# A change to a kernel

A Trainium2 kernel in raw Bass. Each change is traced through the code before it is run; then its result is given, and at the end why.

## The inputs

The reference program's inputs, by name, type and shape:

~~~text
x: float32 [2, 1024, 256]
ctx_1024: float32 [2, 154, 256]
L0_xattn_Wq: float32 [256, 256]
L0_xattn_b_q: float32 [256]
L0_xattn_Wk: float32 [256, 256]
L0_xattn_b_k: float32 [256]
L0_xattn_Wv: float32 [256, 256]
L0_xattn_b_v: float32 [256]
L0_xattn_Wo: float32 [256, 256]
L0_xattn_b_o: float32 [256]
L0_ffn_fast_b: float32 [16, 16]
L0_ffn_w_fc: float32 [1024, 256]
L0_ffn_w_proj: float32 [256, 1024]
L0_ffn_u: float32 [1024, 16]
L0_ffn_v: float32 [16, 256]
L0_ffn_gate: float32 []
L1_xattn_wq_w: float32 [256, 256]
L1_xattn_wk_w: float32 [256, 256]
L1_xattn_wv_w: float32 [256, 256]
L1_xattn_dense_w: float32 [256, 256]
L1_xattn_wq_b: float32 [256]
L1_xattn_wk_b: float32 [256]
L1_xattn_wv_b: float32 [256]
L1_xattn_dense_b: float32 [256]
L1_ffn_w_queries: float32 [256, 256]
L1_ffn_keys: float32 [4, 128, 2, 32]
L1_ffn_down_embed: float32 [4096, 256]
L1_ffn_up_embed: float32 [4096, 256]
L1_ffn_w_gate: float32 [512, 256]
L1_ffn_w_up: float32 [512, 256]
L1_ffn_w_down: float32 [256, 512]
L2_xattn_Wq: float32 [256, 256]
L2_xattn_Wk: float32 [256, 256]
L2_xattn_Wv: float32 [256, 256]
L2_xattn_Wo: float32 [256, 256]
L2_ffn_gate_weight: float32 [8, 256]
L2_ffn_w_gate: float32 [8, 128, 256]
L2_ffn_w_up: float32 [8, 128, 256]
L2_ffn_w_down: float32 [8, 256, 128]
L2_ffn_ws_gate: float32 [256, 256]
L2_ffn_ws_up: float32 [256, 256]
L2_ffn_ws_down: float32 [256, 256]
L3_xattn_Wq: float32 [256, 256]
L3_xattn_bq: float32 [256]
L3_xattn_Wk: float32 [256, 256]
L3_xattn_bk: float32 [256]
L3_xattn_Wv: float32 [256, 256]
L3_xattn_bv: float32 [256]
L3_xattn_Wo: float32 [256, 256]
L3_xattn_bo: float32 [256]
L3_ffn_Wg: float32 [256, 8]
L3_ffn_We: float32 [8, 256, 256]
L3_ffn_be: float32 [8, 256]
~~~

## The kernel

This version passes the check below. Parts that the changes do not touch are left out, as marked.

~~~python
from contextlib import ExitStack
from itertools import groupby
import concourse.bass as bass
import numpy as np
from concourse import mybir
FP, BF, U32 = mybir.dt.float32, mybir.dt.bfloat16, mybir.dt.uint32
ALU, ACT, AX = mybir.AluOpType, mybir.ActivationFunctionType, mybir.AxisListType
P = 128
B, T, D = 2, 1024, 256
S = 154
H, DH = 16, 16
KT = D // P
NCH, CH = 4, 512
TI = CH // P
SR = S - P
SP_ = 160
G4 = 4
EPS = 1e-5
HID0, RANK = 1024, 16
NKEY, TOPK, PH, NEXP1, INTER = 128, 8, 4, 4096, 512
E2, M2 = 8, 10
E3 = 8
U = SP_ // 16
EXT = T + SP_
TOPC = 6
RING, GRP = 20, 4
SLOTS = RING // GRP
NG = PH * TOPK // GRP
UNITS = TI * NG
ROWS1 = TI * PH
BANDS, PAR = 4, 2
SWAP = [lane ^ 1 for lane in range(32)]
MAX_UNITS = [(i, g) for i in range(TI) for g in range(2)]
NU = len(MAX_UNITS)
ATTN_PACK = dict(wk=KT * D, wv=KT * D, bk=2, bv=D, wq=KT * D, bq=2, wo=KT * D, bo=D)
CORR_PACK = ATTN_PACK
FFN0_PACK = dict(fc=8 * D, proj=2 * HID0, ut=HID0, v=D, fbt=RANK, gate=1)
FFN1_PACK = dict(wq=KT * D, keys=2 * 512, wg=KT * INTER, wu=KT * INTER, wd=4 * D)
FFN2_PACK = dict(gu=M2 * KT * 2 * P, down=M2 * D, gate=KT * E2)
FFN3_PACK = dict(we=KT * E3 * D, wo=2 * KT * D, gate=KT * E3, be=D)
HALF = P // 2
CONST_PACK = dict(ident=P, mask8=8, padrow=1, parity=PAR, iota8=8, selh=2 * 32, valid=SP_)
LATE_PACK = dict(iota=T, ctxr=KT * B * SP_)
F2_EARLY = 6 * KT * 2 * P
def columns(pack):
    at, out = 0, {}
    for name, n in pack.items():
        out[name] = slice(at, at + n)
        at += n
    return out, at
A_ORDER = ((0, 0), (0, 1), (1, 0), (1, 1), (0, 2), (0, 3), (1, 2), (1, 3), (2, 0), (2, 1), (2, 2), (2, 3))
POS = {chunk: k for k, chunk in enumerate(A_ORDER)}
KV_AFTER = {1: (1, 0), 5: (1, 1), 7: (2, 0), 9: (2, 1)}
RUNS = [[k for k, _ in run] for _, run in groupby(enumerate(A_ORDER), lambda at: at[1][0])]
PIECES = [A_ORDER[run[0]][0] for run in RUNS] + [3]
PIECE_AT = [n for n, run in enumerate(RUNS) for _ in run]
# ... lines 57 to 71 stand in the diff
TERN_STEPS = (4, 8, 2)
def plan():
    todo, shared, fronts, same = {}, [], [], {}
    def add(engine, item, dur, *first, land=0.0):
        dur = DUR[engine].get(item[0], dur) if engine in DUR else dur
        if (engine, item[0]) == ("PE", "y2") and item[2] == 8:
            dur *= 1.8
        first = [f if f[0] in todo else (f, SIGNAL) for f in first if f]
        if item[0] not in ("ld", "in"):
            if (engine, item[0]) in same:
                n = same[engine, item[0]]
                first.append((n, -todo[n][2]))
            same[engine, item[0]] = (engine, item)
        assert all(f in todo for f, _ in first), (item, first)
        todo[engine, item] = (dur, first, land)
        return engine, item
    banks, parts, small = [None], [None], [None, None]
    use = dict(xa=None, xta=None, xtf=None, x1=None)
    for n, t in dict(ctx=9.0, kv=12.0, const=13.0, x0=15.0, q=17.0, x=24.0, f0=33.0, o=36.0, f1=48.0).items():
        add("SP", ("in", n), 0.1, land=t)
    ld = {(n, 0): ("SP", ("in", n)) for n in ("kv", "q", "o")}
    def load(what, n, land, *first):
        ld[what, n] = add("SP", ("ld", what, n), 0.1, *first, land=land)
    def kv(layer, b):
        item = (layer, b)
        shared.append(("kv",) + item)
        old = (layer - 1, 2 * b + 1) if layer else None
        k1 = add("PE", ("kv",) + item, 3.6, ld["kv", layer], ("SP", ("in", "ctx")), ("SP", ("in", "const")), banks[0])
        k2 = add("ACT", ("kv",) + item, 0.9, k1, parts[0])
        k3 = add("DVE", ("kv",) + item, 7.5 if layer == 2 else 5.0, k2, old and ("PE", ("w",) + old + (G4 - 1,)),
                 ld["rope", 0 if b == 0 else 2] if layer == 2 else None)
        banks[0] = parts[0] = k3
        return k3
    def front(tgt, layer, c, *ready):
        item, f = (tgt, layer, c), len(fronts)
        fronts.append(item)
        shared.append(("X",) + item)
        n1 = add("DVE", ("N1",) + item, 2.7, small[f % 2], *ready)
        n2 = add("ACT", ("N2",) + item, 0.8, n1)
        n3 = add("DVE", ("N3",) + item, 1.3, n2)
        if (tgt, layer) == ("f", 1):
            free = ("DVE", ("mu", UNITS * (c - 1) - 1)) if c >= 2 else None
        else:
            free = use["xa"]
        n4 = add("ACT", ("N4",) + item, 2.4, n3, free, use["x1"])
        small[f % 2] = n4
        xt = "xta" if tgt in ("a", "q") or (tgt, c % 2) == ("z", 1) else "xtf"
        x1 = add("PE", ("X",) + item, 1.3, n4, banks[0], ("SP", ("in", "const")), use[xt])
        use["x1"] = x1
        if (tgt, layer) != ("f", 1):
            use["xa"] = x1
        x2 = add("ACT", ("X",) + item, 1.25, x1)
        banks[0] = x2
        return x2
    def queries(layer, c, xt, k):
        item = (layer, c)
        shared.append(("Q",) + item)
        q1 = add("PE", ("Q",) + item, 3.6, xt, ld["q", PIECE_AT[k]])
        use["xta"] = q1
        old = k >= 2 and ("PE", ("r",) + A_ORDER[k - 2] + (1,))
        if layer < 2:
            banks[0] = add("ACT", ("Q",) + item, 1.3, q1, old)
        else:
            banks[0] = add("DVE", ("Q",) + item, 5.0, q1, old, ld["rope", c])
        return banks[0]
    def attention(layer, c, k, keys_in, queries_in):
        def pe(kind, dur, *at_and_first, n=()):
            return add("PE", (kind, layer, c) + n, dur, *at_and_first)
        def on(engine, kind, *n):
            return engine, (kind, layer, c) + n
        before = A_ORDER[k - 1] if k else None
        for u in range(NU):
            p = pe("p1", 0.8, *((on("DVE", "p1", u - 1),) if u else
                                 (queries_in, keys_in, before and ("DVE", ("y",) + before + (TI - 1,)))), n=(u,))
            top = add("DVE", ("p1", layer, c, u), 1.5, p)
        p = pe("mt", 0.9, top)
        last = add("ACT", ("mt", layer, c), 0.6, p)
        for g in range(2):
            for par in range(PAR):
                p = pe("s", 1.6, last, g and on("ACT", "w", 0), g and on("ACT", "w", 1), n=(g, par))
# ... lines 152 to 164 left out
        if layer < 2:
            bias = add("POOL", ("bo", layer, c), 3.0, (("ACT", ("N4", "a", layer, c)), BIAS_LATER), ld["o", PIECE_AT[k]])
# ... lines 167 to 172 left out
    def ffn0(c, xt, prev):
        for m in range(8):
            p = add("PE", ("h0", c, m), 1.7, xt, *prev, c == 0 and ("ACT", ("tern", 3, 7)), m > 1 and ("ACT", ("h0", c, m - 2)),
                    m and ("PE", ("h0", c, m - 1)))
            sq = add("ACT", ("h0", c, m), 1.3, p)
        use["xtf"] = p
        for i in range(TI):
            p = add("PE", ("y0", c, i), 3.2, sq, i > 1 and ("DVE", ("y0", c, i - 2)), i and ("PE", ("y0", c, i - 1)))
            out = add("DVE", ("y0", c, i), 0.43, p)
        return (out,)
    def ffn1(c, xt, prev):
        p = add("PE", ("q1", c), 3.3, xt, ("SP", ("in", "f1")), *prev)
        done = add("ACT", ("q1", c), 1.25, p)
        def similar(i, *first):
            return add("DVE", ("sm1", c, i), 5.3, add("PE", ("sm1", c, i), 0.8, *first))
        def gates(m, *first):
            g = add("PE", ("gu1", c, m), 3.4, *first)
            a = add("ACT", ("gu1", c, m), 0.9, g)
            return g, add("DVE", ("gu1", c, m), 0.7, a)
# ... lines 192 to 196 left out
        for part in range(4):
            t = add("DVE", ("ix1", c, part), (4.4, 3.6, 3.6, 1.9)[part], a, c >= 2 and ("DVE", ("ga", UNITS * (c - 1) - 1)))
# ... lines 199 to 203 left out
        for i in range(TI):
            p = add("PE", ("y1", c, i), 1.7, done, i > 1 and ("DVE", ("y1", c, i - 2)), i and ("PE", ("y1", c, i - 1)))
            out = add("DVE", ("y1", c, i), 0.43, p)
            outs.append(out)
        for g in range(UNITS * c, UNITS * (c + 1)):
            first, back, last = g % NG == 0, g - SLOTS, g % NG == NG - 1
            i = g // NG % TI
            f = add("POOL", ("gf", g), 4.0, t, back >= 0 and ("POOL", ("ad", back)), back >= 0 and ("DVE", ("ad", back)),
                    land=LAND)
            m = add("DVE", ("mu", g), 1.3, f, g and ("DVE", ("mu", g - 1)))
            a = add("ACT", ("th", g), 2.5, m, g >= 4 and ("DVE", ("ew", g - 4)))
            e = add("DVE", ("ew", g), 0.45, a, g >= 4 and ("ACT", ("sc", g - 4)))
            s = add("ACT", ("sc", g), 0.5, e)
            add("DVE", ("ad", g), 1.65, e, outs[i], g and ("DVE", ("ad", g - 1)))
            p = add("POOL", ("ad", g), 0.8, s, g and ("POOL", ("ad", g - 1)), first and g and ("DVE", ("ga", g - 1)))
            if last:
                add("DVE", ("ga", g), 0.45, p, ("DVE", ("ad", g)))
        return out, t
    def ffn2(c, xt, prev):
        p = add("PE", ("lg2", c), 1.3, xt, ld["f2a", 0], *prev)
        s = add("ACT", ("lg2", c), 0.6, p)
        route = add("DVE", ("lg2", c), 5.5, s)
        free, done, behind = s, [], 2 if c == LAST else 1
        def down(r, *first):
# ... lines 228 to 232 left out
            p = add("PE", ("y2", c, e), 3.4 if e == 8 else 1.8, done[r + 1], *first)
            out = add("DVE", ("y2", c, e), 2.0, p, route)
# ... lines 235 to 237 left out
        for q, m in enumerate(GUS):
            p = add("PE", ("gu2", c, m), 3.4, free, m >= 6 and ld["f2b", 0], (p, 0.0))
            s = add("ACT", ("gu2", c, m), 0.62, p)
            done.append(add("DVE", ("gu2", c, m), 0.7, s, c == LAST and q >= 7 and ("PE", ("y2", c, OUTS[max(q - 8, 0)]))))
# ... lines 242 to 247 left out
        use["xtf"] = ("PE", ("gu2", c, 7))
        return (out,)
    ring_free = ("DVE", ("ga", UNITS * NCH - 1))
    def kv3():
        shared.append(("K3",))
        p = add("PE", ("K3",), 5.2, ld["kv", 3], banks[0])
        k = banks[0] = add("ACT", ("K3",), 1.6, p, ring_free)
        shared.append(("V3",))
        p = add("PE", ("V3",), 5.2, ld["late", 0], banks[0])
        v = banks[0] = add("ACT", ("V3",), 1.4, p, ring_free)
        stored = add("SP", ("vw",), 0.4, v, land=2.2)
        return k, add("SP", ("vr",), 1.6, (stored, 0.0), land=4.0)
    def queries3(c, space):
        xt = front("q", 3, c, x_ready[3, c])
        shared.append(("Q3", c))
        p = add("PE", ("q3", c), 3.7, xt, ld["q", len(PIECES) - 1], banks[0])
        use["xta"] = p
        banks[0] = add("ACT", ("q3", c), 1.6, p, space)
        return banks[0]
    kv_in = {(0, 0): kv(0, 0)}
    xt = front("a", 0, 0, ("SP", ("in", "x0")))
    q_in = queries(0, 0, xt, 0)
    kv_in[0, 1] = kv(0, 1)
    load("kv", 1, 5.0, ("DVE", ("kv", 0, 1)))
# ... lines 272 to 285 left out
    for k, (layer, c) in enumerate(A_ORDER):
        a_out = attention(layer, c, k, kv_in[layer, c // 2], q_in)
        if k in KV_AFTER:
            kl, kb = KV_AFTER[k]
            kv_in[kl, kb] = kv(kl, kb)
            if kb:
                load("kv", kl + 1, 5.0, kv_in[kl, kb])
# ... lines 293 to 295 left out
        if k + 1 < len(A_ORDER):
# ... lines 297 to 302 left out
            if nl == 2 and n_c < NCH - 1:
                load("rope", n_c + 1, 6.0, ("DVE", ("Q", 2, n_c)))
# ... lines 305 to 311 left out
        x_ready[layer + 1, c] = ("DVE", ("ga", UNITS * (c + 1) - 1)) if layer == 1 else prev[0]
# ... lines 313 to 315 left out
        if (layer, c) == (1, NCH - 1):
            load("f2b", 0, 18.0, prev[0])
            load("late", 0, 15.0, ("DVE", ("ga", UNITS * NCH - 1)))
# ... lines 319 to 321 left out
    def correlate(b, keys, queries_in, values):
        for g in range(2):
            p = add("PE", ("co", b, g), 8.7, keys, banks_free, *queries_in)
            a = add("ACT", ("co", b, g), 1.1, p, attn_free, b and ("SP", ("rr", b - 1)))
            stored = add("SP", ("cw", b, g), 0.4, a, land=2.5)
        turned = add("SP", ("cr", b), 0.2, (stored, 0.0), values, land=3.5)
        p = add("PE", ("tp", b), 1.6, turned, a)
        t = add("DVE", ("tp", b), 4.0, p)
        a = add("ACT", ("tp", b), 0.3, t)
# ... lines 331 to 334 left out
    def rolled(b, rolls, values):
        for g in range(2):
            p = add("PE", ("o3", b, g), 8.7, rolls, values)
            a = add("ACT", ("o3", b, g), 1.2, p, ("DVE", ("vs3", 1)), b and ("PE", ("y3", b - 1, TI - 1)))
        bias = add("POOL", ("bo3", b), 6.0, ("ACT", ("N4", "q", 3, 2 * b + 1)), ld["o", len(PIECES) - 1])
        for i in range(TI):
            p = add("PE", ("y3", b, i), 2.4, a, ld["f3", 0], i > 1 and ("DVE", ("y3", b, i - 2)))
            out = add("DVE", ("y3", b, i), 0.95, p, bias)
        return out
    def ffn3(c, xt, prev):
        p = add("PE", ("lg3", c), 1.3, xt, ld["f3", 0], *prev)
        t = add("DVE", ("l3", c), 1.2, p, c and ("DVE", ("lg3", c - 1)))
        a = add("ACT", ("lg3", c), 0.5, t)
        gates = add("DVE", ("lg3", c), 7.0, a, c > 1 and ("DVE", ("u3", c - 2, 4 * TI - 1)))
        n, out = Z_BANKS[c // 2], []
        for y in range(4 * TI):
            p = add("PE", ("u3", c, y), 1.95, (p, 0.0), y >= n and out[y - n], c < 2 and y == 1 and t)
            out.append(add("DVE", ("u3", c, y), 1.1, p, gates))
        use["xta" if c % 2 else "xtf"] = p
        return gates, out[-1]
    def bias3(c, gates):
        shared.append(("Z3", c))
        g = add("PE", ("gt3", c), 0.6, gates, banks[0])
        a = add("ACT", ("gt3", c), 0.7, g)
        g = add("PE", ("be3", c), 1.4, a)
        banks[0] = add("DVE", ("be3", c), 2.0, g, c and ("DVE", ("u3", c - 1, 4 * TI - 1)))
        return banks[0]
    keys = [add("DVE", ("ks3", b), 3.0, keys0, attn_free if b else ring_free) for b in range(B)]
    values = [add("DVE", ("vs3", 0), 3.0, values_in)]
    rolls = correlate(0, keys[0], queries_in[:2], values[0])
    values.append(add("DVE", ("vs3", 1), 3.0, values_in, ("PE", ("co", 0, 1))))
# ... lines 366 to 376 left out
    rank, after = {}, {n: [] for n in todo}
# ... lines 378 to 383 left out
    order = {e: [] for e in ("PE", "ACT", "DVE", "POOL", "SP")}
# ... lines 385 to 399 left out
def build(nc, io):
# ... lines 401 to 407 left out
    with ctx:
# ... lines 409 to 442 left out
        dots, thalf, ew = (sb(s, [P, 4, GRP]) for s in ("dots", "thalf", "ew"))
# ... lines 444 to 467 left out
        for name, n in dict(keysm=PAR * 2 * B * SP_, keyr=2 * B * 2 * 32, va=4 * 512, queries=2 * 2 * CH, qsw=CH, kts=2 * SP_,
                            ksw=2 * SP_, m4=TI * P, mt=CH // 2, sel=8 * P // 2, selr=2 * 64 // 2, prest=2 * CH).items():
# ... lines 470 to 480 left out
        mt = places["mt"].bitcast(BF)
# ... lines 482 to 485 left out
        def vrest(b):
            at = VA_AT + 1024 + b * 512
            return bufB[:, at:at + 512].rearrange("p (g n) -> p g n", g=G4)
# ... lines 489 to 498 left out
        fr_var, fr_std, fr_sc, fr_xn, fr_tp, fr_ev = (
            sem(s) for s in ("fr_var", "fr_std", "fr_sc", "fr_xn", "fr_tp", "fr_ev"))
        kv_k, kv_kt, kv_v, kv_vc, kv_z, kv_p = (sem(s) for s in ("kv_k", "kv_kt", "kv_v", "kv_vc", "kv_z", "kv_p"))
# ... lines 502 to 548 left out
        class Own:
            def __init__(self, eng, s):
                self.eng, self.s, self.n = eng, s, 0
            def mark(self, ins):
                self.n += 1
                ins.then_inc(self.s, 1)
            def wait(self):
                self.eng.wait_ge(self.s, self.n)
            def link(self, ins):
                self.mark(ins)
                self.wait()
# ... lines 560 to 575 left out
        q1 = bf(0, 1024).rearrange("p (g n) -> p g n", g=2)
# ... lines 577 to 608 left out
        be3 = rest3[:, 1024 + KT * E3:1024 + KT * E3 + D]
# ... lines 610 to 637 left out
        def _(eng):
            mm = eng.matmul
            def shared_banks(item):
                before = user_before(item, ("kv", "X", "Q", "Y2", "K3", "V3", "Q3", "Z3"))
# ... lines 642 to 646 left out
                if before[0] == "K3":
                    eng.wait_ge(k3_kt, 2 * B)
                    return
                if before[0] == "V3":
# ... lines 651 to 658 left out
                if before[0] == "X":
                    eng.wait_ge(fr_ev, KT * (front_of[before[1:]] + 1))
                elif before[0] == "kv":
# ... lines 662 to 666 left out
            def transposes(tgt, layer, c):
                f = front_of[tgt, layer, c]
                eng.wait_ge(ld_const, 16)
                shared_banks(("X", tgt, layer, c))
# ... lines 671 to 676 left out
            def project(layer, c):
                shared_banks(("Q", layer, c))
# ... lines 679 to 684 left out
            def kv(layer, b):
# ... lines 686 to 688 left out
                shared_banks(("kv", layer, b))
# ... lines 690 to 723 left out
            def score(layer, c, g, par):
# ... lines 725 to 736 left out
                for z in range(BANDS):
                    ins = mm(bank(z), sel[band(z), 2 * g + par, :], mt[band(z), :], start=False, stop=True)
                ins.then_inc(at_s2, 1)
            def score_rest(layer, c, g):
# ... lines 741 to 747 left out
                for side in range(2):
                    for z in range(2):
                        r = band(2 * side + z)
                        ins = mm(psum[half(z), side, :], selr[r, g, :], mt[r, :], start=False, stop=True, skip_group_check=True)
                ins.then_inc(at_s2, 1)
            def weigh(layer, c, G):
# ... lines 754 to 758 left out
                mm(bank(at), vrest(b)[:, G, :], prest[:, G % 2, :], start=True, stop=False, skip_group_check=True)
# ... lines 760 to 843 left out
            def similar1(c, i):
# ... lines 845 to 848 left out
                for p in range(2):
                    for z in range(2):
                        r = slice(64 * z, 64 * z + 64)
                        ins = mm(psum[:, 6 + z, 256 * p:256 * (p + 1)], q1[r, p, i * P:(i + 1) * P],
# ... lines 853 to 906 left out
            def keys3():
                eng.wait_ge(ld_kv, 16 * 4)
                shared_banks(("K3",))
# ... lines 910 to 914 left out
            def values3():
                eng.wait_ge(ld_late, 16)
                shared_banks(("V3",))
# ... lines 918 to 924 left out
            def q3(c):
# ... lines 926 to 995 left out
            def bias3(c):
                eng.wait_ge(f3_gs, c + 1)
                for t in range(TI):
                    ins = mm(psum[:, 4 + t // 2, (t % 2) * D:(t % 2 + 1) * D], gatet[0:E3, t * P:(t + 1) * P], be3[0:E3, :],
# ... lines 1000 to 1017 left out
            work = {"X": transposes, "Q": project, "kv": kv, "p1": first_pass, "mt": turn_max, "s": score, "r": score_rest,
                    "w": weigh, "t": turn_back, "o": turn_out, "y": project_out, "tern": tern, "low": low, "h0": hidden0, "y0": out0,
                    "q1": queries1, "sm1": similar1, "gu1": gate1, "y1": out1, "lg2": logits2, "gu2": gate2_up2, "y2": out2,
                    "K3": keys3, "V3": values3, "q3": q3, "co": corr, "tp": top, "o3": out3, "y3": project3, "lg3": logits3,
                    "gt3": turn_gates3, "be3": bias3, "u3": experts3}
# ... lines 1023 to 1026 left out
        def _(eng):
            act = eng.activation
            own = Own(eng, own_act)
            def gathered_sums(g):
# ... lines 1031 to 1034 left out
                for j in range(GRP):
                    row = ring[:, at + j, 0:D]
                    own.mark(act(row, row, ACT.Identity, accum_out=dots[:, g % 4, j:j + 1]))
                own.wait()
                act(thalf[:, g % 4, :], dots[:, g % 4, :], ACT.Tanh, scale=0.5).then_inc(f1_th, 1)
            def weighted_rows(g):
                at = GRP * (g % SLOTS)
                eng.wait_ge(f1_ew, g + 1)
                for j in (3,):
                    row = ring[:, at + j, D:2 * D]
                    ins = act(row, row, ACT.Copy, scale=ew[:, g % 4, j:j + 1])
# ... lines 1046 to 1079 left out
            def kv(layer, b):
# ... lines 1081 to 1086 left out
            def turn_max(layer, c):
# ... lines 1088 to 1091 left out
                act(mt[:, :], bank(0), ACT.Copy).then_inc(at_mts, 1)
# ... lines 1093 to 1130 left out
            def queries1(c):
                for p in range(2):
                    eng.wait_ge(f1_q, 2 * c + p + 1)
                    act(q1[:, p, :], bank(6 + p), ACT.Copy).then_inc(f1_qt, 1)
# ... lines 1135 to 1159 left out
            def q3(c):
# ... lines 1161 to 1194 left out
            work = {"th": gathered_sums, "sc": weighted_rows, "N2": deviation, "N4": norm, "X": transposes, "Q": project,
                    "kv": kv, "mt": turn_max, "s": score, "r": score_rest, "w": weigh, "o": turn_out, "tern": tern, "h0": hidden0, "q1": queries1, "gu1": gate1, "tk1": top1,
                    "lg2": logits2, "gu2": gate2_up2, "K3": keys3, "V3": values3, "q3": q3, "co": corr, "tp": top, "o3": out3,
                    "lg3": logits3, "gt3": turn_gates3}
# ... lines 1199 to 1202 left out
        def _(eng):
# ... lines 1204 to 1212 left out
            def weights_of(g):
# ... lines 1214 to 1217 left out
                own.link(stt(ew[:, s, :], dots[:, s, :], 0.5, prob[c % 2][:, at:at + GRP], ALU.mult, ALU.mult))
                stt(ew[:, s, :], thalf[:, s, :], 1.0, ew[:, s, :], ALU.add, ALU.mult).then_inc(f1_ew, 1)
            def add_rows(g):
# ... lines 1221 to 1226 left out
                own.link(stt(x, ring[:, at, D:2 * D], ew[:, g % 4, 0:1], x, ALU.mult, ALU.add))
                own.link(stt(x, ring[:, at + 1, D:2 * D], ew[:, g % 4, 1:2], x, ALU.mult, ALU.add))
                stt(x, ring[:, at + 2, D:2 * D], ew[:, g % 4, 2:3], x, ALU.mult, ALU.add).then_inc(f1_acc, 1)
# ... lines 1230 to 1234 left out
            def variance(tgt, layer, c):
# ... lines 1236 to 1251 left out
                for i in range(TI):
                    own.mark(eng.bn_stats(stats[:, i, :], x_sb[:, c * TI + i, :]))
                own.wait()
                for i in range(TI):
                    own.mark(eng.bn_aggr(mv[:, z, i, :], stats[:, i, :]))
                own.wait()
# ... lines 1258 to 1269 left out
            def project(layer, c):
                k = chunk(layer, c)
                if layer == 2:
# ... lines 1273 to 1276 left out
                    for g in range(2):
                        own.mark(stt(q[:, g, :], bank(4 + g), 0.25, cos, ALU.mult, ALU.mult))
# ... lines 1279 to 1284 left out
            def selectors():
                eng.wait_ge(ld_const, 16)
                own.link(eng.tensor_reduce(rows8[:, :], ident.rearrange("p (z r) -> p r z", z=BANDS)[:, 0:8, :], AX.X, ALU.add))
# ... lines 1288 to 1290 left out
            def kv(layer, b):
# ... lines 1292 to 1296 left out
                if layer == 2:
# ... lines 1298 to 1300 left out
                    own.mark(tt(kts[:, :, 0:S], kts[:, :, 0:S], cos, ALU.mult))
                    own.mark(tt(ksw[:, :, 0:S], ksw[:, :, 0:S], sin, ALU.mult))
                    own.wait()
# ... lines 1304 to 1311 left out
                eng.wait_ge(kv_z, 1)
# ... lines 1313 to 1315 left out
                tt(vmain(b).rearrange("p (h n) -> p h n", h=H)[:, :, 0:DH], psum[:, 5, 0:D].rearrange("p (h d) -> p h d", h=H),
                   bias.rearrange("p (h d) -> p h d", h=H), ALU.add)
                for z in range(4):
                    r = slice(32 * z, 32 * z + SR)
                    ins = tt(vrest(b)[r, :, z * 32:z * 32 + DH],
# ... lines 1321 to 1323 left out
            def first_pass(layer, c, u):
# ... lines 1325 to 1328 left out
                eng.reduce_max(m4[:, i, :].rearrange("p (z r) -> p z r", z=BANDS)[:, :, PAR * g:PAR * g + PAR],
                               psum[:, 0:BANDS, 0:PAR * S].rearrange("p z (a s) -> p z a s", a=PAR), AX.X).then_inc(at_mx, 1)
            def turn_back(layer, c, G):
# ... lines 1332 to 1334 left out
                own.link(eng.reciprocal(oden[:, G], sums_and_values[:, :, :, DH]))
                tt(onorm[:, :, G * 4 * DH:(G + 1) * 4 * DH].rearrange("p i (j d) -> p i j d", j=4), sums_and_values[:, :, :, 0:DH],
                   cast(oden[:, G].unsqueeze(3), [P, TI, 4, DH]), ALU.mult).then_inc(at_on, 1)
# ... lines 1338 to 1343 left out
            def scales(n):
# ... lines 1345 to 1347 left out
                own.link(eng.tensor_reduce(absum[:, rows], src, AX.X, ALU.add, apply_absolute_value=True))
                own.link(ts(sclip[:, rows], absum[:, rows], 1.0 / (D if n < 2 else HID0), 1e-5, ALU.mult, ALU.max))
                own.mark(ts(hi_th[:, rows], sclip[:, rows], 0.5, None, ALU.mult))
                own.link(ts(lo_th[:, rows], sclip[:, rows], -0.5, None, ALU.mult))
            def ternary(rows):
                for r in rows:
                    nat, n_ = (fcnat[:, r, :], D) if r < 8 else (projnat[:, r - 8, :], HID0)
                    own.mark(ts(tplus[:, 0:n_], nat, hi_th[:, r:r + 1], sclip[:, r:r + 1], ALU.is_gt, ALU.mult))
                    own.link(ts(tminus[:, 0:n_], nat, lo_th[:, r:r + 1], sclip[:, r:r + 1], ALU.is_lt, ALU.mult))
                    own.link(tt(nat, tplus[:, 0:n_], tminus[:, 0:n_], ALU.subtract))
            def tern(r, n):
# ... lines 1359 to 1364 left out
                if r == 2:
                    ternary((8 + n,))
                    if n == 1:
                        eng.sem_inc(tn_proj, 1)
# ... lines 1369 to 1374 left out
            def similar1(c, i):
# ... lines 1376 to 1379 left out
                for p in range(2):
                    for h in range(PH):
                        own.mark(eng.max(topv[:, p, i * PH + h, :], sims(p, h)))
                own.wait()
# ... lines 1384 to 1390 left out
            def top1(c):
                eng.wait_ge(f1_tk, 4 * c + 4)
                own.mark(eng.tensor_copy(topf, topi))
                own.link(tt(sums, cast(topv[:, 0].unsqueeze(3), [P, ROWS1, 8, 8]), cast(topv[:, 1].unsqueeze(2), [P, ROWS1, 8, 8]), ALU.add))
                for r in range(ROWS1):
                    own.mark(eng.max(best[:, r, :], sums[:, r].rearrange("p i j -> p (i j)")))
                own.wait()
                tt(ex1, best, cast(best[:, :, 0:1], [P, ROWS1, 8]), ALU.subtract).then_inc(f1_sc, 1)
            def rows1(c, part):
                own.wait()
                if part == 0:
                    for r in range(ROWS1):
                        own.mark(eng.max_index(pos[:, r * 8:r * 8 + 8], best[:, r, :], sums[:, r].rearrange("p i j -> p (i j)")))
                    own.wait()
                    own.link(ts(side[0].bitcast(U32), pos, 3, None, ALU.logical_shift_right))
                    own.link(ts(pos, pos, 7, None, ALU.bitwise_and))
                    for z in range(2):
                        own.mark(eng.tensor_copy(side[z], side[z].bitcast(U32)))
                if part in (1, 2):
# ... lines 1410 to 1413 left out
                    own.mark(eng.reduce_sum(side[z], sums.rearrange("p r k j -> p (r k) j"), AX.X))
                if part == 3:
# ... lines 1416 to 1420 left out
                    own.link(eng.reduce_sum(esum, ex1, AX.X))
# ... lines 1422 to 1427 left out
            def best_two(src, tv, ti, tf):
                for i in range(TI):
                    own.mark(eng.max(tv[:, i, :], src[:, i * 8:(i + 1) * 8]))
                own.wait()
                for i in range(TI):
                    own.mark(eng.max_index(ti[:, i, :], tv[:, i, :], src[:, i * 8:(i + 1) * 8]))
                own.wait()
                own.link(eng.tensor_copy(tf, ti))
            def spread(comb, tv, tf, scale):
                shape = [P, TI, 8]
                for r in range(2):
                    own.mark(tt(comb[r], cast(tf[:, :, r:r + 1], shape), cast(iota8.unsqueeze(1), shape), ALU.is_equal))
                own.wait()
                for r in range(2):
                    own.mark(tt(comb[r], comb[r], cast(tv[:, :, r:r + 1], shape), ALU.mult))
                own.wait()
# ... lines 1444 to 1469 left out
            def keys3(b):
# ... lines 1471 to 1473 left out
                else:
                    for g in range(2):
                        for z in range(B):
                            own.mark(eng.memset(k3t[:, g, z * SP_ + S:(z + 1) * SP_], 0.0))
                    own.wait()
# ... lines 1479 to 1495 left out
            def top(b):
# ... lines 1497 to 1500 left out
                own.mark(eng.max_index(topj[r, :], topm[r, :], cor[r, :]))
                tt(topw[r, :], topm[r, :], cast(topm[r, 0:1], [H, 8]), ALU.subtract).then_inc(tp_n, 1)
            def rolls(b, n):
# ... lines 1504 to 1510 left out
                if n == TOPC - 1:
                    eng.sem_inc(tp_r, 1)
            def weights3(b, r):
                eng.wait_ge(tp_n, b + 1)
                own.wait()
                own.link(eng.tensor_copy(topjf[r, :], topj[r, :]))
                own.link(ts(topjf[r, :], topjf[r, :], -1.0, float(T), ALU.mult, ALU.add))
                own.link(ts(topm[r, :], topjf[r, :], float(T), float(T), ALU.is_ge, ALU.mult))
                own.link(tt(topjf[r, :], topjf[r, :], topm[r, :], ALU.subtract))
                eng.wait_ge(tp_e, b + 1)
                own.link(eng.reduce_sum(rsum3[r, 0:1], topw[r, 0:TOPC], AX.X))
                own.link(eng.reciprocal(rsum3[r, 1:2], rsum3[r, 0:1]))
                own.link(ts(topw[r, :], topw[r, :], rsum3[r, 1:2], None, ALU.mult))
            def project3(b, i):
                eng.wait_ge(o3_bo, b + 1)
                eng.wait_ge(o3_y, TI * b + i + 1)
                own.mark(add_x(2 * b, i, psum[:, 2 * (i % 2), 0:D]))
                own.wait()
                add_x(2 * b, TI + i, psum[:, 2 * (i % 2) + 1, 0:D]).then_inc(o3_x, 1)
            def shifted3(c):
                eng.wait_ge(f3_lg, c + 1)
                lg = psum[:, 6, 0:TI * E3].rearrange("p (i e) -> p i e", i=TI)
                own.link(eng.reduce_max(mx3, lg, AX.X))
                tt(ex3.rearrange("p (i e) -> p i e", i=TI), lg, cast(mx3.unsqueeze(2), [P, TI, E3]), ALU.subtract).then_inc(f3_ls, 1)
            def gates3(c):
                shape = [P, TI, E3]
                ex = ex3.rearrange("p (i e) -> p i e", i=TI)
                if c >= 2:
                    eng.wait_ge(f3_gp, c - 1)
                eng.wait_ge(f3_ex, c + 1)
                own.link(eng.reduce_sum(s3[0], ex, AX.X))
                own.link(eng.reciprocal(s3[1], s3[0]))
                own.link(tt(pr3.rearrange("p (i e) -> p i e", i=TI), ex, cast(s3[1].unsqueeze(2), shape), ALU.mult))
                best_two(pr3, tv3, ti3, tf3)
                own.link(tt(s3[2], tv3[:, :, 0], tv3[:, :, 1], ALU.add))
                own.link(eng.reciprocal(s3[3], s3[2]))
                spread(comb3[c % 2], tv3, tf3, s3[3])
                eng.sem_inc(f3_gt, 1)
            added3 = [0]
            def bias3(c):
                eng.wait_ge(f3_b, c + 1)
                if added3[0]:
                    eng.wait_ge(f3_x, added3[0])
                for t in range(TI):
                    ins = add_x(c, t, psum[:, 4 + t // 2, (t % 2) * D:(t % 2 + 1) * D])
                    if t < TI - 1:
                        own.mark(ins)
                own.wait()
                ins.then_inc(f3_bx, 1)
                eng.wait_ge(f3_bx, c + 1)
            def experts3(c, y):
                i, K = y // 4, TI * 4 * c + y
                eng.wait_ge(f3_y, K + 1)
                if K:
                    eng.wait_ge(f3_x, K)
                own.wait()
                for r in range(2):
                    e = 2 * (y % 4) + r
                    ins = stt(x_sb[:, c * TI + i, :], psum[:, unit_bank3(c, y), r * D:(r + 1) * D], comb3[c % 2][0][:, i, e:e + 1],
                              x_sb[:, c * TI + i, :], ALU.mult, ALU.add)
                    if r == 0:
                        own.link(ins)
                ins.then_inc(f3_x, 1)
                added3[0] = K + 1
            work = {"mu": multiply, "ew": weights_of, "ad": add_rows, "ga": add_half, "N1": variance, "N3": factors,
                    "Q": project, "kv": kv, "p1": first_pass, "t": turn_back, "y": project_out, "tern": tern, "low": low,
                    "y0": out0, "sm1": similar1, "gu1": gate1, "tk1": top1, "ix1": rows1, "y1": out1,
                    "lg2": logits2, "gu2": gate2_up2, "y2": out2, "ks3": keys3, "vs3": values3, "tp": top, "tq": rolls,
                    "y3": project3, "l3": shifted3, "lg3": gates3, "be3": bias3, "u3": experts3}
            for item in order["DVE"]:
                if item[0] in work:
                    work[item[0]](*item[1:])
        @block.gpsimd
        def _(eng):
            own = Own(eng, own_pool)
            for b in range(B):
                own.mark(eng.memset(vmain(b).rearrange("p (h n) -> p h n", h=H)[:, :, DH:32], 1.0))
                own.mark(eng.memset(vrest(b), 0.0))
            own.mark(eng.memset(m4, 0.0))
            own.wait()
# ... lines 1591 to 1598 stand in the diff
                    eng.wait_ge(f1_idx, 2 * (c + 1))
                if g >= SLOTS:
                    eng.wait_ge(f1_acc, g - SLOTS + 1)
                for j in range(GRP):
                    if g >= SLOTS and j == GRP - 1:
                        eng.wait_ge(f1_half, g - SLOTS + 1)
                    eng.indirect_dma_start(ring[:, s * GRP + j, :], None, io["table"],
                                           bass.IndirectOffsetOnAxis(ap=rowid[c % 2][:, at + j:at + j + 1], axis=0))\
                        .then_inc(gathered[s], 16)
            def add_rows(g):
                at = GRP * (g % SLOTS)
                up = ring[:, at + 3, D:2 * D]
                eng.wait_ge(f1_wt, g + 1)
                if g % NG == 0:
                    if g:
                        eng.wait_ge(f1_tile, g // NG)
                    eng.tensor_copy(half_sum[:, :], up).then_inc(f1_half, 1)
                else:
                    eng.wait_ge(f1_half, g)
                    eng.tensor_tensor(half_sum[:, :], half_sum[:, :], up, ALU.add).then_inc(f1_half, 1)
            def add_bias(layer, c):
                eng.wait_ge(ld_o, 16 * (PIECE_AT[chunk(layer, c)] + 1))
                eng.wait_ge(fr_xn, TI * (front_of["a", layer, c] + 1))
                for i in range(TI):
                    ins = eng.tensor_tensor(x_sb[:, c * TI + i, :], x_sb[:, c * TI + i, :], wattn[:, AC["bo"]], ALU.add)
                ins.then_inc(at_bo, 1)
            def add_bias3(b):
                eng.wait_ge(ld_o, 16 * len(PIECES))
                eng.wait_ge(fr_xn, TI * (front_of["q", 3, 2 * b + 1] + 1))
                for t in range(8 * b, 8 * b + 8):
                    ins = eng.tensor_tensor(x_sb[:, t, :], x_sb[:, t, :], wattn[:, AC["bo"]], ALU.add)
                ins.then_inc(o3_bo, 1)
            work = {"gf": fetch, "ad": add_rows, "bo": add_bias, "bo3": add_bias3}
            for item in order["POOL"]:
                work[item[0]](*item[1:])
            eng.drain().then_inc(end_pool, 1)
        @block.sync
        def _(eng):
            loads = {}
            def load(dst, src, s):
                loads[s.name] = (s, loads.get(s.name, (s, 0))[1] + 16)
                eng.dma_start(dst, src).then_inc(s, 16)
            def weights(layer, names, s):
                cols = slice(AC[names[0]].start, AC[names[-1]].stop)
                load(wattn[:, cols], io[f"attn{layer}"][:, cols], s)
            x_in = io["x"].rearrange("(i p) d -> p i d", p=P)
            load(ctxt[:, :, :].rearrange("p k n -> p (k n)"), io["ctxt"], ld_ctx)
            load(ctx4[:, :], io["ctx4"], ld_ctx)
            weights(0, ("wk", "bv"), ld_kv)
            load(const[:, :], io["const"], ld_const)
            load(x_sb[:, 0:TI, :], x_in[:, 0:TI, :], ld_x0)
            weights(0, ("wq", "bq"), ld_q)
            load(x_sb[:, TI:, :], x_in[:, TI:, :], ld_x)
            load(raw0, io["ffn0"], ld_f0)
            weights(0, ("wo", "bo"), ld_o)
            load(wf[:, 4096:4096 + F1N], io["ffn1"], ld_f1)
            load(gate2[:, :], io["ffn2"][:, F2["gate"]], ld_f2a)
            def refill(what, n):
                if what == "kv":
                    eng.wait_ge(kv_v, B * n)
                    eng.wait_ge(kv_vc, B * n)
                    weights(n, ("wk", "bv"), ld_kv)
                if what == "q":
                    k = RUNS[n - 1][-1]
                    eng.wait_ge(sk_p, k + 1)
                    weights(PIECES[n], ("wq", "bq"), ld_q)
                if what == "o":
                    eng.wait_ge(at_wo, TI * (RUNS[n - 1][-1] + 1))
                    if PIECES[n - 1] < 2:
                        eng.wait_ge(at_bo, RUNS[n - 1][-1] + 1)
                    weights(PIECES[n], ("wo", "bo") if PIECES[n] < 3 else ("bo", "bo"), ld_o)
                if what == "rope":
                    if n == 0:
                        eng.wait_ge(f0_x, TI * NCH)
                    else:
                        eng.wait_ge(sk_p, chunk(2, n - 1) + 1)
                        eng.wait_ge(kv_p, 2 * B + (1 if n < 3 else 2))
                    load(rope, io["rope"][:, :, (n % 2) * CH:(n % 2 + 1) * CH], ld_rope)
                if what == "f2a":
                    eng.wait_ge(f0_x, TI * NCH)
# ... lines 1679 to 1694 left out
            def turn_values3():
                ring_left(eng)
                eng.wait_ge(k3_wr, 16 * 4)
                for b in range(B):
                    for g in range(2):
                        src = scrv[b].rearrange("(u s) (a h d) -> a h s u d", s=16, a=2, d=DH)[g]
# ... lines 1701 to 1754 left out
def constants():
    p = np.arange(P)
    selh = np.zeros((P, 2, 32), np.float32)
    for a in range(2):
        selh[p, a, 8 * a + p // 16] = 1.0 / DH
    mask8 = (p[:, None] // 16 == np.arange(8)[None]).astype(np.float32)
    padrow = np.where(p % 32 < SR, 0.0, -3e38).astype(np.float32)[:, None]
    parity = (p[:, None] // DH % 2 == np.arange(2)[None]).astype(np.float32)
# ... lines 1763 to 1767 left out
    inv = (np.float32(10000.0) ** (-np.arange(0, DH, 2, dtype=np.float32) / np.float32(DH))).astype(np.float32)
    ang = (np.arange(T, dtype=np.float32)[None, :] * inv[:, None]).astype(np.float32)
    d = p % DH
# ... lines 1771 to 1773 left out
def kernel(**inputs):
# ... lines 1775 to 1778 left out
    def attention(wq, wk, wv, wo, bq, bk, bv, bo):
        return packed(ATTN_PACK, wq=by_rows(wq), wk=by_rows(wk), wv=by_rows(wv), wo=by_rows(wo), bq=per_feature(bq),
                      bk=per_feature(bk), bv=on_all(bv), bo=on_all(bo))
    l0, l1, l2, l3 = ({k[9:]: v for k, v in a.items() if k.startswith(f"L{i}_xattn")} for i in range(4))
# ... lines 1783 to 1787 left out
    rest[..., :SR] = ctx[:, P:].transpose(0, 2, 1)[:, :, None]
# ... lines 1789 to 1797 left out
    arrays["attn3"] = packed(CORR_PACK, wq=by_rows(l3["Wq"]), wk=by_rows(l3["Wk"]), wv=by_rows(l3["Wv"]), wo=by_rows(l3["Wo"]),
                            bq=per_feature(l3["bq"]), bk=per_feature(l3["bk"]), bv=on_all(l3["bv"]), bo=on_all(l3["bo"]))
# ... lines 1800 to 1812 left out
    wo = l3["Wo"].reshape(4, HALF, D).transpose(1, 0, 2)
# ... lines 1814 to 1816 left out
    ins, io = {}, {}
# ... lines 1818 to 1824 left out
~~~

## The check

Each version is built for the chip and then run in the instruction-level simulator with its race detector on. The run must end, and the outputs must be finite and agree with the reference within bounds. A version can fail by a data race, a semaphore race, a deadlock, NaN or inf, wrong values, a read of memory that it has not written, or a refusal by the build. The simulator fills memory that was never written with NaN and refuses most reads of bytes that still belong to an earlier tile.

## Change 1, to the kernel above

~~~diff
--- before.py
+++ after.py
@@ -57,15 +57,15 @@
 GUS = (8, 9, 0, 1, 2, 3, 4, 5, 6, 7)
 OUTS = (8, 0, 1, 2, 3, 4, 5, 6, 7)
 DUR = dict(
-    PE=dict(kv=4.0, X=1.3, Q=3.7, p1=0.85, mt=0.8, s=1.6, r=1.45, w=2.3, t=0.52, o=0.7, y=1.0, h0=1.9, y0=3.6, q1=4.0, sm1=1.3,
-            gu1=4.2, y1=2.1, lg2=2.5, gu2=3.8, y2=2.4, K3=5.2, V3=5.2, q3=3.7, co=8.7, tp=1.6, o3=8.7, y3=2.4, lg3=1.3, gt3=0.6,
-            be3=1.4, u3=1.95),
-    ACT=dict(kv=0.9, N2=1.2, N4=2.1, X=1.2, Q=1.4, mt=0.65, s=2.3, r=1.5, w=0.65, o=0.65, h0=1.3, q1=1.25, gu1=1.3,
-             th=2.7, sc=0.55, lg2=1.4, gu2=1.0, K3=1.6, V3=1.4, q3=1.6, co=1.1, tp=0.3, o3=1.2, lg3=0.5, gt3=0.7),
-    DVE=dict(kv=3.2, N1=2.6, N3=1.0, p1=1.45, t=0.7, y=0.45, h0=0.78, y0=0.45, sm1=4.3, gu1=0.72, mu=1.27,
-             ew=0.45, ad=1.7, ga=0.45, Q=6.2, lg2=5.5, gu2=0.72, y2=1.95, ks3=3.0, vs3=3.0, tp=4.0, y3=0.95, l3=1.2, lg3=7.0,
-             be3=2.0, u3=1.1),
-    POOL=dict(bo=3.7, gf=5.0, ad=0.8, bo3=6.0))
+    PE=dict(kv=3.9, X=1.45, Q=4.1, p1=1.0, mt=0.7, s=1.6, r=1.5, w=2.4, t=0.5, o=0.75, y=1.1, h0=2.0, y0=3.7, q1=4.6, sm1=1.25,
+            gu1=4.9, y1=2.1, lg2=2.6, gu2=3.95, y2=2.4, K3=3.9, V3=6.4, q3=3.7, co=8.8, tp=3.0, o3=9.5, y3=2.0, lg3=2.2, gt3=0.6,
+            be3=1.9, u3=1.9),
+    ACT=dict(kv=0.9, N2=1.2, N4=2.05, X=1.1, Q=1.35, mt=0.6, s=2.4, r=1.4, w=0.6, o=0.6, h0=1.2, q1=1.15, gu1=1.45,
+             th=2.05, sc=0.5, lg2=1.4, gu2=1.1, K3=1.3, V3=1.2, q3=1.55, co=1.0, tp=0.5, o3=1.1, lg3=0.6, gt3=0.6),
+    DVE=dict(kv=3.1, N1=2.05, N3=0.97, p1=1.45, t=0.64, y=0.43, h0=0.7, y0=0.43, sm1=3.9, gu1=0.69, mu=1.25,
+             ew=0.41, ad=1.6, ga=0.42, Q=5.6, lg2=5.0, gu2=0.69, y2=1.5, ks3=2.95, vs3=2.9, tp=3.8, y3=0.85, l3=1.0, lg3=6.5,
+             be3=1.9, u3=0.98),
+    POOL=dict(bo=3.2, gf=5.1, ad=0.8, bo3=5.6))
 SIGNAL, LAND, BIAS_LATER = 0.22, 4.0, 10.0
 Z_BANKS = (2, 4)
 LAST = NCH - 1
@@ -1591,8 +1591,9 @@
             eng.sem_inc(at_mz, 1)
             for b in range(B):
                 for j in range(4):
-                    ins = eng.memset(vrest(b)[32 * j:32 * j + SR, :, j * 32 + DH:j * 32 + 32], 1.0)
-            ins.then_inc(kv_z, 1)
+                    own.mark(eng.memset(vrest(b)[32 * j:32 * j + SR, :, j * 32 + DH:j * 32 + 32], 1.0))
+            own.wait()
+            eng.sem_inc(kv_z, 1)
             def fetch(g):
                 c, s, at = g // UNITS, g % SLOTS, g % UNITS * GRP
                 if at == 0:
~~~

### Trace

1. Hunk by hunk.
- Hunk 1 alters only numbers in `DUR`: durations for PE, ACT, DVE and POOL items. It touches no buffer or semaphore directly; `plan()` reads them through `dur = DUR[engine].get(item[0], dur)`, so the per-engine `order` lists may change.
- Hunk 2, in the gpsimd block: eight memsets of `vrest(b)[32*j:32*j+SR, :, j*32+DH:j*32+32]` are each marked on `own_pool`, then `own.wait()`, then `eng.sem_inc(kv_z, 1)` replaces `ins.then_inc(kv_z, 1)` on the last memset.

2. Hunk 2, counts on `own_pool`. `Own.mark` does `self.n += 1` and `ins.then_inc(self.s, 1)`; `wait` is `wait_ge(self.s, self.n)`. Before the hunk: for b in 0..1, two marks each give n = 4, then the `m4` memset gives n = 5, and `own.wait()` waits for 5. `eng.sem_inc(at_mz, 1)` follows. New marks: b = 0, j = 0..3 gives n = 6..9; b = 1 gives n = 10..13. The wait is `own_pool >= 13`, and 13 increments come from 13 memsets on the same engine ahead of it. Nothing later in the printed Pool code calls `own.mark`: `fetch`, `add_rows`, `add_bias` and `add_bias3` use other semaphores. The wait is met exactly, so no hang arises here.

3. Does any instruction carry two increments now? In the new text each memset has only `own.mark`'s `then_inc`. The `kv_z` increment is by `sem_inc`, the form already used for `at_mz`. `kv_z` still reaches 1 once, and the DVE waits `eng.wait_ge(kv_z, 1)`. The count matches its reader.

4. Can the `sem_inc` fire too early? The Trainium skill, on PSUM, warns that an increment on a sequencer instruction is not a completion signal, since prior engine instructions may only be dispatched. Here the preceding `own.wait()` holds the sequencer until all 13 memsets have posted their completion increments. So at `kv_z = 1` every memset has landed. In the old form, only the last memset (b = 1, j = 3) posted `kv_z`; the other seven were not explicitly awaited. In the new form Pool itself waits for all of them. That closes it.

5. Are the new marks racing one another? The four memsets of one b write partitions 0..25, 32..57, 64..89, 96..121 (SR = 154 − 128 = 26), with columns j*32+16..j*32+32. These are disjoint by partition. Two values of b use `at = VA_AT + 1024 + b*512`, disjoint 512-wide regions. Their overlap with the earlier `memset(vrest(b), 0.0)` is separated by the first `own.wait()` at 5. Semaphore `own_pool` is incremented by one engine and waited on by that engine; `wait_ge 13` is met only by all 13. This also closes the semaphore-race question for the pair.

6. Readers and writers of those bytes. The DVE `kv` writes `vrest(b)[r, :, z*32:z*32+DH]`, the first 16 columns of each block, following `eng.wait_ge(kv_z, 1)`. The PE reads `vrest(b)[:, G, :]` in `weigh`, ordered through DVE's kv increments. With `kv_z` signifying all memsets, that transitive order covers every block. The printed DVE code places the wait before the `tt` writes.

7. Does the added wait delay Pool into a cycle? The Pool queue waits on its own memsets only, which depend on nothing printed. Following work, such as `fetch` and `add_bias`, comes afterwards as before. No other engine must act first. No cycle.

8. Hunk 1: key coverage. Old PE keys: kv X Q p1 mt s r w t o y h0 y0 q1 sm1 gu1 y1 lg2 gu2 y2 K3 V3 q3 co tp o3 y3 lg3 gt3 be3 u3; the new list has the same. ACT: kv N2 N4 X Q mt s r w o h0 q1 gu1 th sc lg2 gu2 K3 V3 q3 co tp o3 lg3 gt3, same. DVE: kv N1 N3 p1 t y h0 y0 sm1 gu1 mu ew ad ga Q lg2 gu2 y2 ks3 vs3 tp y3 l3 lg3 be3 u3, same. POOL: bo gf ad bo3, same. So no lookup changes kind; only values move.

9. Question: may a different order break a dependency? `add` records predecessors in `todo` with `assert all(f in todo ...)`, and the dependency graph does not read durations in any printed line. The special case `dur *= 1.8` affects a number only. The order is built in omitted lines 366 to 399; the printed `rank, after` and `order` suggest a priority list over the graph. Whether it respects every edge cannot be read here. Any order that respects the edges is acyclic across engines for waits that mirror the edges.

10. Question: are there waits by count that assume a fixed relative order among items not tied by edges? First: same-kind items on one engine are chained by `same[engine, item[0]]`, with `first.append((n, -todo[n][2]))`, so counters such as `f1_wt`, `at_mx` and `tp_n` rise in creation order whatever the durations. For example `eng.wait_ge(f1_ew, g + 1)` matches the g-th `ew`.

11. Second: shared banks. `shared.append(...)` occurs at creation, not at scheduling, and `user_before(item, ...)` in `shared_banks` reads that creation list. `banks[0]` chains consecutive users. So PSUM bank reuse does not depend on durations either.

12. Third: state tracked at emission time in the DVE. `added3[0] = K + 1` in `experts3`, and `bias3` waits `f3_x >= added3[0]` if nonzero. This tracks emitted order, so it adapts when `be3` moves among `u3`. Conversely `experts3` after `bias3` reads `x_sb` tiles that `bias3` wrote: `bias3` ends with `eng.wait_ge(f3_bx, c + 1)` and `own.wait()`, so its additions have landed. Inside one `u3`, `own.link(ins)` separates the two. Order-robust.

13. Fourth: DVE scratch shared between kinds. `rows1` opens with `own.wait()`, covering marks left by its own earlier parts or an interleaved item. `top1` ends in `tt(ex1...).then_inc(f1_sc, 1)`, not marked; `ex1` is rewritten by ACT, whose lines are left out, and the later `reduce_sum(esum, ex1)` sits in part 3, with lines 1416 to 1420 left out. `weights3` opens with `wait_ge(tp_n)` and `own.wait()`, covering the `topj` mark in `top`. `mu` may fall between `ix1` parts: the ring and `dots` do not share bytes with `sums`; the lines that place the ring and `sums` are left out. `ew[:, s, :]` reuse at g − 4 is an edge on `sc`, g − 4, and on ACT the `accum_out` into `dots[:, g % 4]` carries an edge from `ew`, g − 4.

14. Fifth: the Pool order. `fetch(g)` waits `f1_acc >= g − SLOTS + 1` and `f1_half >= g − SLOTS + 1`; SLOTS = 5. For g = 5 these need `ad` 0 on both engines, and the plan has the edges `("POOL", ("ad", back))` and `("DVE", ("ad", back))`, so Pool's `ad` 0 precedes `gf` 5 in Pool order. For the final g = 127 (UNITS = 4·8 = 32, times 4), back = 122, likewise. `gf` getting 5.1 against 5.0 cannot invert that. `bo` waits `fr_xn`, mirrored by edge `N4`; its duration drop to 3.2 may move it relative to `gf`, but both remain behind their edges.

15. Sixth: `x_sb` readers against `bo`. Line 166 adds `bo` with edge N4, and `at_bo` is its signal; the consumer `y` on the DVE is in lines left out. The wait by count is unaffected by duration since `bo` items are chained.

16. Seventh: TensorE. `K3` went from 5.2 to 3.9 and `V3` to 6.4; `tp` from 1.6 to 3.0. Items `co`, `o3`, `y3`, `u3` use banks ordered by edges such as `banks_free` and `Z_BANKS`, partly in omitted lines. An unmirrored bank conflict would require an order in which a missing edge shows up; the printed text shows none, and `user_before` covers shared ones. This remains the only residual risk.

17. Weighing. Hunk 2 makes Pool itself wait for the memsets before `kv_z`, and its counts close at 13. Hunk 1 retunes a list scheduler whose edges and waits do not use durations in the printed code. The riskiest new access is the DVE write and PE read of `vrest` after `kv_z`, closed by `own.wait()` ahead of `eng.sem_inc(kv_z, 1)`. A changed interleaving that exposes an unlisted dependency in left-out lines is possible but not shown. The forecast is a pass.

Verdict before the run: it passes the check (chance of passing: 85 in 100).

### Result

The version passed the check. It also gave the right result on a Trainium2 chip.

## Why change 1 passed

A near version failed with a data race:

~~~text
RaceCondition: Serialization hazard (Pool instruction with Q7 core 0 writing SBUF partitions 32-47 then Pool instruction with Q7 core 2 writing SBUF partitions 32-47): the earlier instruction is Pool instruction #15 and engine Pool is only synchronized with Pool instructions through #9 when the current instruction issues; two Q7 cores both reading, or both writing, the same 16 SBUF partitions at the same time can corrupt data and hang the Pool engine (seen on trn2 hardware). Make the Pool engine wait for the earlier instruction's completion before it issues the current one.
Earlier instruction:
[cut]
~~~

From that version to this one:

~~~diff
--- before.py
+++ after.py
@@ -1592,6 +1592,7 @@
             for b in range(B):
                 for j in range(4):
-                    ins = eng.memset(vrest(b)[32 * j:32 * j + SR, :, j * 32 + DH:j * 32 + 32], 1.0)
-            ins.then_inc(kv_z, 1)
+                    own.mark(eng.memset(vrest(b)[32 * j:32 * j + SR, :, j * 32 + DH:j * 32 + 32], 1.0))
+            own.wait()
+            eng.sem_inc(kv_z, 1)
             def fetch(g):
                 c, s, at = g // UNITS, g % SLOTS, g % UNITS * GRP
~~~

The weak point is the eight `vrest(b)` memsets that start at partition `32 * j`. Cores are counted from the operand's start, so for `j = 1` core 0 serves partitions 32-47. A later Pool compute instruction that starts at partition 0 over all partitions serves the same 32-47 with core 2.

The near version's message names exactly that pair of cores, both writing. It adds that two Q7 cores on the same 16 partitions at once can corrupt data and hang the engine. Its remedy is that Pool waits for the earlier instruction's completion. The GPSIMD page agrees that consecutive Pool instructions are not a barrier between cores.

With `ins.then_inc(kv_z, 1)` Pool itself waited for none of these memsets. The message's #9 fits the `m4` memset, the last one awaited; then #15 would be `b = 1, j = 1` (an inference). The later instruction is cut off; it is not one of the short memsets, since none of them uses core 2, and it is likely a `tensor_tensor` of `add_bias`.

Now each memset is marked and `own.wait()` holds Pool until 13 increments have come.

The old lines also stand in the passing kernel. What protected them there is likely a chain from `kv_z` through the DVE to `fr_xn` in that schedule; the orders are not printed.

The trace in hindsight. The forecast was right, but the decisive hazard was missed. Steps 2 and 4 decided it: the count of 13 is correct and `own.wait()` does hold Pool until every memset has completed. Their use was tied only to `kv_z` readers, not to the next Pool instruction.

Step 16 overstates with "This remains the only residual risk": steps 9, 13 and 15 had themselves left points open on lines that are not printed. The trace also never weighed the Q7 overlap, in which core 0 of a memset starting at 32 and core 2 of a Pool instruction starting at 0 share partitions 32-47; `own.wait()` closes it in this version. Step 17 names the wrong access as the riskiest: the near version failed on two Pool instructions, not on the DVE write or the PE read of `vrest`. Step 5 compared the memsets with one another and with the earlier zeroing, and stopped there.

Steps 9, 11, 13, 15 and 16 rested partly on left-out lines. For this version the simulator pass and the right chip result settle their doubt about unseen orders.

To carry over. When two Pool instructions that both read or both write start at different partitions, check that Pool itself waits for the earlier one's completion before the later one lets another Q7 core touch the same 16 partitions, even if their bytes differ. Recheck this when a schedule is retuned, since an indirect chain through other engines may vanish.
